# A change to a kernel

A Trainium2 kernel in raw Bass for eight cores. Each change is traced through the code before it is run; then its result is given, and at the end why.

## The inputs

The reference program's inputs, by name, type and shape, before any split over the cores:

~~~text
L0_attn_x: float32 [4, 2048, 2048]
L0_attn_g_norm: float32 [2048]
L0_attn_Wq: float32 [2048, 2048]
L0_attn_Wkv: float32 [2048, 256]
L0_attn_Wout: float32 [2048, 2048]
L0_attn_g_out: float32 [2048]
L0_ffn_w_gate: float32 [8192, 2048]
L0_ffn_w_up: float32 [8192, 2048]
L0_ffn_w_down: float32 [2048, 8192]
~~~

## The kernel

This version passes the check below. Parts that the changes do not touch are left out, as marked.

~~~python
import itertools
import numpy as np
import ml_dtypes
from contextlib import ExitStack
import concourse.bass as bass
import concourse.mybir as mybir
from concourse.bass_utils import run_bass_kernel_spmd
F32 = mybir.dt.float32
BF16 = mybir.dt.bfloat16
I32 = mybir.dt.int32
F8 = mybir.dt.float8e4
AF = mybir.ActivationFunctionType
ALU = mybir.AluOpType
AX = mybir.AxisListType
BF = ml_dtypes.bfloat16
EPS = 1e-5
D, S, SA, I = 2048, 1024, 2048, 8192
DC, H, TT, TA, AC = 16, 16, 8, 16, 64
NSL = 128
SL_A, SL_B, SL_C, SL_D = 32, 28, 64, 24
N1 = SL_A + SL_B + SL_C + SL_D
KD = N1 - NSL
ND = 64 - KD
OT = 26
VALUES_AT = ((), (), (0,), (1,), (2,), (3,), (4, 5), (6,), (7,), (8,), (9,), (10, 11), (12,), (13,), (14,), (15,))
NW, NG, QG = 8, 8, 8
MAGIC = 12582912.0
C_FW = float(np.float32(1.0) / np.float32(np.sqrt(np.float32(I))))
class Seq:
    def __init__(self, sem):
        self.sem, self.n = sem, 0
    def at(self, inst):
        inst.then_inc(self.sem, 1)
        self.n += 1
        return self.n
def build_program():
    nc = bass.Bass("TRN2", target_bir_lowering=False)
    def din(name, shape, dt=F32):
        return nc.dram_tensor(name, list(shape), dt, kind="ExternalInput").ap()
    x_own = din("x_own", [S, D]).rearrange("(t p) d -> t p d", p=128)
    x_oth = din("x_oth", [S, D]).rearrange("(t p) d -> t p d", p=128)
    g_normT = din("g_normT", [128, DC])
# ... lines 43 to 45 left out
    WoutG = din("WoutG", [4, 128, 4, D])
    WgT = din("WgT", [AC, 128, D])
    WuT = din("WuT", [AC, 128, D])
    WdT = din("WdT", [AC, 128, D])
    IDN = din("IDN", [128, 128], BF16)
    IDN32 = din("IDN32", [128, 128], F32)
    H128 = din("H128", [128, 128], BF16)
    H64x2 = din("H64x2", [128, 128], BF16)
    OUT = nc.dram_tensor("OUT", [S, D], F32, kind="ExternalOutput").ap().rearrange(
        "(t p) d -> t p d", p=128)
    s_scr = nc.dram_tensor("s_scr", [S, D], F32).ap().rearrange("(t p) d -> t p d", p=128)
    z1_scr = nc.dram_tensor("z1_scr", [NW, AC, 128, 256], BF16).ap()
    z1_rd = z1_scr.rearrange("w a (z q) f -> w (a z) q f", z=2)
    wd_scr = nc.dram_tensor("wd_scr", [128, AC, D], F8).ap()
    es = ExitStack()
    with es:
        def sbt(nm, shp, dt, st=es):
            return st.enter_context(nc.sbuf_tensor(nm, shp, dt))
        def pst(nm, shp, dt, st=es):
            return st.enter_context(nc.psum_tensor(nm, shp, dt))
        def sem(nm):
            return es.enter_context(nc.semaphore(nm))
        def sems(nm, n):
            return [sem(f"{nm}{i}") for i in range(n)]
        sid = sbt("sid", [128, 128], BF16)
        sh128 = sbt("sh128", [128, 128], BF16)
        sh64 = sbt("sh64", [128, 128], BF16)
        gT = sbt("gT", [128, DC], F32)
        epsB = sbt("epsB", [128, 4], F32)
        mB = sbt("mB", [128, 3], F32)
        thrB = sbt("thrB", [128, 3], F32)
        stats6 = sbt("stats6", [128, 2, 4, 6], F32)
        stats2 = sbt("stats2", [128, 2, 2], F32)
        sqv = sbt("sqv", [128, 2, 2], F32)
        rstd = sbt("rstd", [128, 2, 2], F32)
        nbias = sbt("nbias", [128, 2, 2], F32)
        wsum = sbt("wsum", [128, 3], F32)
        wdabs = sbt("wdabs", [128, AC], F32)
        amaxv = sbt("amaxv", [128, 1], F32)
        sclv = sbt("sclv", [128, 1], F32)
# ... lines 86 to 88 left out
        md128 = sbt("md128", [128, 1], F32)
        zmx = sbt("zmx", [128, NG], F32)
        zm1 = sbt("zm1", [128, 1], F32)
        zt2 = sbt("zt2", [128, NW], F32)
        zr = sbt("zr", [128, 1], F32)
        zsc = sbt("zsc", [128, 2], F32)
        s2md = sbt("s2md", [128, NW], F32)
        fx = ExitStack()
        ones32 = sbt("ones32", [128, 128], F32, fx)
        iaT = sbt("iaT", [128, DC, S], BF16, fx)
        aivB = sbt("aivB", [128, S], F32, fx)
        wraw = sbt("wraw", [128, 4, D], F32, fx)
        ph = ExitStack()
        sid32 = sbt("sid32", [128, 128], F32, ph)
        khT = sbt("khT", [128, SA], BF16, ph)
        vT1 = sbt("vT1", [128, TA, 132], BF16, ph)
        kss = sbt("kss", [128, TA], F32, ph)
        ksc = sbt("ksc", [128, TA], F32, ph)
        wabs = sbt("wabs", [128, NSL], F32, ph)
        ksqd = sbt("ksqd", [128, 128], BF16, ph)
        dg = sbt("dg", [128, 128], F32, ph)
        qss = sbt("qss", [128, 2, 4], F32, ph)
        qsd = sbt("qsd", [128, 2, 4], F32, ph)
        qrc = sbt("qrc", [128, 2, 4], F32, ph)
        avr = sbt("avr", [128, 3, 3], F32, ph)
        pw = ExitStack()
        xaT = sbt("xaT", [128, DC, S], BF16, pw)
# ... lines 116 to 142 left out
        pw.close()
        ph.close()
        pp = ExitStack()
        tp = [pst(f"tp{i}", [128, 1024], BF16, pp) for i in range(2)]
        kvp = pst("kvp", [128, 512], F32, pp)
        ktp = pst("ktp", [128, 1024], BF16, pp)
        qp = [pst(f"qp{i}", [128, 512], F32, pp) for i in range(3)]
        qtp = pst("qtp", [128, 1024], BF16, pp)
        pp.close()
        pp = ExitStack()
        psS = [pst(f"psS{i}", [128, 1024], F32, pp) for i in range(2)]
        pav = [pst(f"pav{i}", [128, 512], F32, pp) for i in range(3)]
        pot = pst("pot", [128, 1024], BF16, pp)
        pp.close()
        pp = ExitStack()
        pwo = [pst(f"pwo{i}", [128, D], F32, pp) for i in range(2)]
        pp.close()
        wsg = sbt("wsg", [128, 2, D], BF16, fx)
        wt = sbt("wt", [128, 2, 2, DC, 128], F8, fx)
        gs = sbt("gs", [128, 2, S], F32, fx)
        sg = sbt("sg", [128, 2, S], F32, fx)
        yv = sbt("yv", [128, S], F32, fx)
        yhi = sbt("yhi", [128, 2, S], BF16, fx)
        ylo = sbt("ylo", [128, 2, S], BF16, fx)
        z1st = sbt("z1st", [128, 2, NW, 2, 128], BF16, fx)
        wdraw = sbt("wdraw", [128, 3, D], F32, fx)
        wdsg = sbt("wdsg", [128, 2, D], BF16, fx)
        wd8s = sbt("wd8s", [128, 2, D], F8, fx)
        fx.close()
        pp = ExitStack()
        pg = pst("pg", [128, 1024], F32, pp)
        pu = pst("pu", [128, 1024], F32, pp)
        pz = pst("pz", [128, 1024], F32, pp)
        pm = pst("pm", [128, 512], F32, pp)
        pp.close()
        ph = ExitStack()
        wd8 = sbt("wd8", [128, AC, D], F8, ph)
        z1r = sbt("z1r", [128, 3, QG, 2, 128], BF16, ph)
        z2 = sbt("z2", [128, NG, 1024], F32, ph)
        qst = sbt("qst", [128, 2, 1024], BF16, ph)
        y2T = sbt("y2T", [128, AC, 128], BF16, ph)
        sil = sbt("sil", [128, 2, 512], F32, ph)
        sx = sbt("sx", [128, 2, 2, 512], F32, ph)
        ph.close()
        pp = ExitStack()
        pd = pst("pd", [128, 2048], F32, pp)
        pzw = [pst(f"pzw{i}", [128, 512], F32, pp) for i in range(2)]
        pt = [pst(f"pt{i}", [128, 1024], BF16, pp) for i in range(2)]
        pp.close()
        stage_end = sem("stage_end")
        vsem, asem = sem("vector_seq"), sem("scalar_seq")
        ld_const, ld_wkv, ld_go = sem("ld_const"), sem("ld_wkv"), sem("ld_go")
# ... lines 195 to 214 left out
        ld_wd, wd_abs, wd_sum, wd_bc, wd_thr = (sems("ld_wd", 3), sem("wd_abs"), sem("wd_sum"), sem("wd_bc"),
                                                sem("wd_thr"))
        wd_sgn, wd_q, st_wd = sem("wd_sgn"), sem("wd_q"), sems("st_wd", 2)
        ld_wd8, ld_z1 = sems("ld_wd8", NG), sems("ld_z1", 3)
        z2_mm, z2_ev, z_q, z_s2 = sem("z2_mm"), sem("z2_ev"), sem("z_q"), sem("z_s2")
        t_tr, t_ev, d_mm, d_silu, d_mul, o_rdy = (sem("t_tr"), sem("t_ev"), sem("d_mm"), sem("d_silu"),
                                                  sem("d_mul"), sem("o_rdy"))
        ld_sx, st_o = sems("ld_sx", 2), sems("st_o", 2)
        def end_stage(eng):
            eng.drain().then_inc(stage_end, 1)
        def begin_stage(eng, k):
            eng.wait_ge(stage_end, 5 * k)
        def wd_items(oc):
            if oc < OT:
                return range(ND * oc // OT, ND * (oc + 1) // OT)
            return range(ND + 64 * (oc - OT - 1) // (62 - OT), ND + 64 * (oc - OT) // (62 - OT)) if OT < oc < 63 else range(0)
        def slabs_a(i):
            return range(SL_A * i // TA, SL_A * (i + 1) // TA)
        def slabs_b(u):
            return range(SL_A + SL_B * u // 32, SL_A + SL_B * (u + 1) // 32)
        def slabs_c(h):
            k0 = SL_A + SL_B
            return range(k0 + SL_C * h // H, k0 + SL_C * (h + 1) // H)
        def slabs_d(t):
            k0 = SL_A + SL_B + SL_C
            return range(k0 + SL_D * t // 7, k0 + SL_D * (t + 1) // 7) if t < 7 else range(0)
        def on_act(k):
            return k < SL_A or k >= SL_A + SL_B + SL_C or (k < SL_A + SL_B and k % 2 == 0)
        act_count = list(itertools.accumulate(int(on_act(k)) for k in range(N1)))
        dve_count = [k + 1 - n for k, n in enumerate(act_count)]
        def slab_out(k):
            return wabs[:, k:k + 1] if k < NSL else wdabs[:, k - NSL:k - NSL + 1]
        def wait_slab_used(eng, k):
            if on_act(k):
                eng.wait_ge(m_act, act_count[k])
            else:
                eng.wait_ge(m_dve, dve_count[k])
        def wait_slab(eng, k):
            eng.wait_ge(ld_ring[k % 4], 16 * (k // 4 + 1))
        def sync_prog(sync):
            def ldslab(k):
                if k >= 4:
                    wait_slab_used(sync, k - 4)
                sync.dma_start(out=wraw[:, k % 4, :], in_=(WgT, WuT, WdT)[k // 64][k % 64]).then_inc(ld_ring[k % 4], 16)
            def ldx(i):
                if i >= 3:
                    if i - 3 < TT:
                        sync.wait_ge(i_q, i - 2)
                    else:
                        sync.wait_ge(xab_rdy, i - 2)
                sync.dma_start(out=xt[:, i % 3, :], in_=x_own[i] if i < TT else x_oth[i - TT]
                               ).then_inc(ld_x[i % 3], 16)
            ldx(0)
# ... lines 268 to 300 left out
            def ldgu(oc):
                for mi, w in enumerate((WgT, WuT)):
                    sl = 2 * mi + oc % 2
                    sync.wait_ge(w_q, 2 * (oc - 2) + mi + 1)
                    sync.dma_start(out=wraw[:, sl, :], in_=w[oc]).then_inc(ld_ring[sl], 16)
            def ldwd(k):
                if k >= 3:
                    if k - 3 < ND:
                        sync.wait_ge(wd_abs, k - 2)
                    else:
                        sync.wait_ge(wd_q, k - 2 - ND)
                sync.dma_start(out=wdraw[:, k % 3, :], in_=WdT[KD + k if k < ND else k - ND]).then_inc(ld_wd[k % 3], 16)
            def stz1(oc):
                sync.wait_ge(z_lo, oc + 1)
                sync.dma_start(out=z1_scr[:, oc, :, :].rearrange("w i f -> i w f"),
                               in_=z1st[:, oc % 2, :, :, :].rearrange("p w h t -> p w (h t)")
                               ).then_inc(st_z1[oc % 2], 16)
            ldwd(0)
            ldwd(1)
            for oc in range(AC):
                if oc + 2 < AC:
                    ldgu(oc + 2)
                for k in wd_items(oc):
                    if k >= ND:
                        j = k - ND
                        sync.wait_ge(wd_q, j + 1)
                        sync.dma_start(out=wd_scr[:, j, :], in_=wd8s[:, j % 2, :]).then_inc(st_wd[j % 2], 16)
                    if k + 2 < ND + 64:
                        ldwd(k + 2)
                if oc:
                    stz1(oc - 1)
            stz1(AC - 1)
            for b in range(2):
                sync.wait_ge(st_wd[b], 16 * 32)
                sync.wait_ge(st_z1[b], 16 * 32)
            end_stage(sync)
            begin_stage(sync, 2)
            def ldz1(m):
                if m >= 3:
                    sync.wait_ge(z2_mm, 2 * (m - 3) + 2)
                sync.dma_start(out=z1r[:, m % 3, :, :, :].rearrange("p q h t -> p q (h t)"),
                               in_=z1_rd[m // NG, :, (m % NG) * QG:(m % NG + 1) * QG, :]).then_inc(ld_z1[m % 3], 16)
            for m in range(NW * NG):
                ldz1(m)
                if 2 <= m < 2 + NG:
                    g = m - 2
                    sync.dma_start(out=wd8[:, g * QG:(g + 1) * QG, :], in_=wd_scr[:, g * QG:(g + 1) * QG, :]
                                   ).then_inc(ld_wd8[g], 16)
        def gpsimd_prog(gpsimd):
            gpsimd.wait_ge(ld_x[0], 16)
            gpsimd.dma_start(out=wkv[:], in_=WkvG).then_inc(ld_wkv, 16)
            for g in range(4):
                if g < 2:
                    gpsimd.wait_ge(xab_rdy, 5 + 5 * g)
                else:
                    gpsimd.wait_ge(q_mm, 8 * (g - 1))
                gpsimd.dma_start(out=wq[:, g % 2, :, :], in_=WqG[g]).then_inc(ld_wq[g % 2], 16)
            gpsimd.wait_ge(q_mm, 32)
            gpsimd.wait_ge(q_trev, 32)
            gpsimd.dma_start(out=goB[:], in_=g_outB).then_inc(ld_go, 16)
            for g in range(4):
                gpsimd.wait_ge(s_exp, TA * (3 * g + 2))
                gpsimd.dma_start(out=wout[:, g * 4:(g + 1) * 4, :], in_=WoutG[g]).then_inc(ld_wo[g], 16)
            end_stage(gpsimd)
            begin_stage(gpsimd, 1)
            end_stage(gpsimd)
            begin_stage(gpsimd, 2)
            def ldsx(n):
                c = slice((n % 4) * 512, (n % 4 + 1) * 512)
                gpsimd.dma_start(out=sx[:, n % 2, 0, :], in_=s_scr[n // 4][:, c]).then_inc(ld_sx[n % 2], 16)
                gpsimd.dma_start(out=sx[:, n % 2, 1, :], in_=x_own[n // 4][:, c]).then_inc(ld_sx[n % 2], 16)
            for b in range(2):
                gpsimd.wait_ge(st_s[b], 16 * (TT // 2))
            ldsx(0)
            ldsx(1)
            for n in range(4 * NW):
                c = slice((n % 4) * 512, (n % 4 + 1) * 512)
                gpsimd.wait_ge(o_rdy, n + 1)
                gpsimd.dma_start(out=OUT[n // 4][:, c], in_=sx[:, n % 2, 1, :]).then_inc(st_o[n % 2], 16)
                if n + 2 < 4 * NW:
                    gpsimd.wait_ge(st_o[n % 2], 16 * (n // 2 + 1))
                    ldsx(n + 2)
            for b in range(2):
                gpsimd.wait_ge(st_o[b], 16 * 2 * NW)
        def tensor_prog(tensor):
            def mm(out, w, x, start, stop, skip=False):
                return tensor.matmul(out, w, x, start=start, stop=stop, skip_group_check=skip)
            tensor.wait_ge(ld_const, 80)
            tensor.wait_ge(ones_rdy, 1)
            tensor.wait_ge(ld_wkv, 16)
            for i in range(TA):
                tensor.wait_ge(xab_rdy, i + 1)
                for g in range(2):
                    if i:
                        if i - 1 < TT:
                            tensor.wait_ge(i_trev, 2 * (i - 1) + g + 1)
                        else:
                            tensor.wait_ge(xtr_ev, 2 * (i - 1) + g + 1)
                    for j in range(8):
# ... lines 400 to 406 left out
                for c in range(DC):
                    lhs = xaT[:, c, i * 128:(i + 1) * 128] if i < TT else xoT[:, i % 2, c, :]
                    t = mm(kvp[:, 0:256], lhs, wkv[:, c, :], c == 0, c == DC - 1)
                t.then_inc(kv_mm, 1)
                tensor.wait_ge(k_ev, i + 1)
# ... lines 412 to 414 left out
                if i < TT:
# ... lines 416 to 423 left out
                    if i:
                        tensor.wait_ge(i_ai, i)
                    mm(qp[0][:, 0:128], ones32[:], dg[:], True, True).then_inc(i_bc, 1)
            def q_transp(u):
                tensor.wait_ge(q_n, u + 1)
                if u:
                    tensor.wait_ge(q_trev, u)
                for j in range(4):
                    t = tensor.transpose(qtp[:, j * 128:(j + 1) * 128], qn[:, u % 3, j * 128:(j + 1) * 128], sid[:])
                t.then_inc(q_tr, 1)
# ... lines 434 to 448 left out
            def scores(n):
                h, kc = n // TA, n % TA
                if n >= 2:
                    tensor.wait_ge(s_exp, n - 1)
                for ns in range(2):
                    t = mm(psS[n % 2][:, ns * 512:(ns + 1) * 512], khT[:, kc * 128:(kc + 1) * 128],
                           qhT[:, h, ns * 512:(ns + 1) * 512], True, True)
                t.then_inc(s_mm, 1)
# ... lines 457 to 470 left out
            def o_transp(h):
                tensor.wait_ge(av_ev, 3 * h + 3)
                if h:
                    tensor.wait_ge(o_trev, h)
                for q in range(TT):
                    t = tensor.transpose(pot[:, q * 128:(q + 1) * 128], oh[:, h % 2, q, :], sid[:])
                t.then_inc(o_tr, 1)
# ... lines 478 to 492 left out
            for t8 in range(TT):
                for c in range(DC):
                    for n in range(4):
                        if c == 0 and t8 >= 2:
                            tensor.wait_ge(w_ev, 4 * (t8 - 2) + n + 1)
                        t = mm(pwo[t8 % 2][:, n * 512:(n + 1) * 512], qhT[:, c, t8 * 128:(t8 + 1) * 128],
                               wout[:, c, n * 512:(n + 1) * 512], c == 0, c == DC - 1)
                t.then_inc(w_mm, 1)
            tensor.wait_ge(m_sum, 1)
            tensor.wait_ge(w_ev, 4 * (TT - 1))
            mm(pwo[0][:, 0:2], ones32[:], wsum[:, 0:2], True, True).then_inc(m_bc, 1)
            end_stage(tensor)
            begin_stage(tensor, 1)
            def chain(oc, mi):
                ps, done = ((pg, g_mm), (pu, u_mm))[mi]
                tensor.wait_ge(w_q, 2 * oc + mi + 1)
                if oc:
                    tensor.wait_ge((g_ev, y_rdy)[mi], oc)
                for c in range(DC):
                    for ns in range(2):
                        t = mm(ps[:, ns * 512:(ns + 1) * 512], wt[:, oc % 2, mi, c, :],
                               iaT[:, c, ns * 512:(ns + 1) * 512], c == 0, c == DC - 1)
                t.then_inc(done, 1)
            def hadamard(oc):
                tensor.wait_ge(y_lo, oc + 1)
                if oc:
                    tensor.wait_ge(z_lo, oc)
                for ns in range(2):
                    cols = slice(ns * 512, (ns + 1) * 512)
                    mm(pz[:, cols], sh128[:], yhi[:, oc % 2, cols], True, False)
                    t = mm(pz[:, cols], sh128[:], ylo[:, oc % 2, cols], False, True)
                t.then_inc(h_mm, 1)
            for oc in range(AC):
                chain(oc, 0)
                if oc > 0:
                    hadamard(oc - 1)
                if oc == OT:
                    tensor.wait_ge(wd_sum, 1)
                    mm(pm[:, 0:1], ones32[:], wsum[:, 2:3], True, True).then_inc(wd_bc, 1)
                chain(oc, 1)
            hadamard(AC - 1)
            end_stage(tensor)
            begin_stage(tensor, 2)
            def second(w, g):
                m = w * NG + g
                tensor.wait_ge(ld_z1[m % 3], 16 * (m // 3 + 1))
                for hb in range(2):
                    if m:
                        tensor.wait_ge(z2_ev, 2 * (m - 1) + hb + 1)
                    for k in range(4):
                        q = hb * 4 + k
                        ps = pzw[hb][:, k * 128:(k + 1) * 128]
                        mm(ps, z1r[:, m % 3, q, 0, :], sh64[:], True, False)
                        t = mm(ps, z1r[:, m % 3, q, 1, :], sh64[:], False, True)
                    t.then_inc(z2_mm, 1)
            def transp(w, g):
                m = w * NG + g
                tensor.wait_ge(z_q, m + 1)
                if m >= 2:
                    tensor.wait_ge(t_ev, m - 1)
                for k in range(QG):
                    t = tensor.transpose(pt[g % 2][:, k * 128:(k + 1) * 128], qst[:, g % 2, k * 128:(k + 1) * 128],
                                         sid[:])
                t.then_inc(t_tr, 1)
            def down(w, g):
                tensor.wait_ge(t_ev, w * NG + g + 1)
                if w == 0:
                    tensor.wait_ge(ld_wd8[g], 16)
                for k in range(QG):
                    q = g * QG + k
                    for n in range(4):
                        if q == 0 and w:
                            tensor.wait_ge(d_silu, 4 * (w - 1) + n + 1)
                        t = mm(pd[:, n * 512:(n + 1) * 512], y2T[:, q, :], wd8[:, q, n * 512:(n + 1) * 512],
                               q == 0, q == AC - 1)
                if g == NG - 1:
                    t.then_inc(d_mm, 1)
            for w in range(-2, NW):
                for g in range(NG):
                    if w >= 0:
                        down(w, g)
                    if 0 <= w + 1 < NW:
                        transp(w + 1, g)
                    if w + 2 < NW:
                        second(w + 2, g)
        def vector_prog(vector):
            vq = Seq(vsem)
            def after(n):
                vector.wait_ge(vsem, n)
            vector.memset(ones32[:], 1.0).then_inc(ones_rdy, 1)
            vector.memset(epsB[:, 0:1], EPS)
            vector.memset(epsB[:, 1:2], EPS * EPS)
            vector.memset(epsB[:, 2:3], 1e-12 / 16.0)
            vector.memset(epsB[:, 3:4], 1e-12 / 4096.0).then_inc(ones_rdy, 1)
            vector.memset(vT1[:, :, 128:129], 1.0)
            vector.wait_ge(ld_const, 80)
            def moments(i):
                p = i % 2
                vector.wait_ge(ld_x[i % 3], 16 * (i // 3 + 1))
                for c in range(4):
                    n = vq.at(vector.bn_stats(stats6[:, p, c, :], xt[:, i % 3, c * 512:(c + 1) * 512]))
                after(n)
                if i >= 2:
                    vector.wait_ge(nb_rdy, i - 1)
                    vector.wait_ge(std_rdy, i - 1)
                vector.bn_aggr(stats2[:, p, :], stats6[:, p, :, :]).then_inc(var_rdy, 1)
            def rscales(i):
                p = i % 2
                vector.wait_ge(std_rdy, i + 1)
                if i >= 2:
                    vector.wait_ge(xab_rdy, i - 1)
                    vector.wait_ge(xn_rdy, min(i - 1, TT))
                after(vq.at(vector.reciprocal(rstd[:, p, :], sqv[:, p, :])))
                vector.tensor_scalar(nbias[:, p, :], rstd[:, p, :], stats2[:, p, 0:1], -1.0, ALU.mult, ALU.mult
                                     ).then_inc(nb_rdy, 1)
# ... lines 608 to 624 left out
            def x_evict(i):
                for g in range(2):
                    dst = xaT[:, g * 8:g * 8 + 8, i * 128:(i + 1) * 128] if i < TT else xoT[:, i % 2, g * 8:g * 8 + 8, :]
                    vector.wait_ge(xtr, 2 * i + g + 1)
                    if i - 2 >= TT:
                        vector.wait_ge(kv_mm, i - 1)
                    vector.tensor_mul(dst, tp[g][:, :].rearrange("p (c t) -> p c t", c=8),
                                      gT[:, g * 8:g * 8 + 8].rearrange("p (c o) -> p c o", o=1).broadcast_to([128, 8, 128])
                                      ).then_inc(xtr_ev, 1)
            def kv_evict(i):
                vector.wait_ge(kv_mm, i + 1)
                vector.wait_ge(xtr, 2 * i + 2)
                vector.tensor_copy(xab[:, i % 2, 0:128], kvp[:, 0:128]).then_inc(k_ev, 1)
                vector.tensor_copy(vT1[:, i, 0:128], kvp[:, 128:256]).then_inc(v_ev, 1)
            def k_evict(i):
                vector.wait_ge(k_tr, i + 1)
                vector.tensor_copy(khT[:, i * 128:(i + 1) * 128], ktp[:, 0:128]).then_inc(k_trev, 1)
            def a_evict(i):
                vector.wait_ge(i_bc, i + 1)
                vector.tensor_copy(aivB[:, i * 128:(i + 1) * 128], qp[0][:, 0:128]).then_inc(i_ai, 1)
# ... lines 645 to 662 left out
            def slab_sum(k):
                wait_slab(vector, k)
                vector.tensor_reduce(slab_out(k), wraw[:, k % 4, :], AX.X, ALU.add, apply_absolute_value=True
                                     ).then_inc(m_dve, 1)
# ... lines 667 to 686 left out
            def o_evict(h):
                vector.wait_ge(o_tr, h + 1)
                vector.tensor_copy(qhT[:, h, :], pot[:, :]).then_inc(o_trev, 1)
# ... lines 690 to 735 left out
            after(vq.at(vector.tensor_scalar(mB[:, 0:2], pwo[0][:, 0:2], 1.0 / (I * D), EPS, ALU.mult, ALU.max)))
            vector.tensor_scalar_mul(thrB[:, 0:2], mB[:, 0:2], 0.5)
            vector.wait_ge(i_ai, TT)
            vector.tensor_scalar_mul(aivB[:], aivB[:], mB[:, 0:1])
# ... lines 740 to 743 left out
            def tern(oc):
                for mi in range(2):
                    sl = 2 * mi + oc % 2
                    vector.wait_ge(w_sgn, 2 * oc + mi + 1)
                    if oc >= 2:
                        vector.wait_ge((g_mm, u_mm)[mi], oc - 1)
                    vector.scalar_tensor_tensor(wt[:, oc % 2, mi, :, :], wraw[:, sl, :], thrB[:, mi:mi + 1],
                                                wsg[:, mi, :], ALU.is_gt, ALU.min, saturate=False).then_inc(w_q, 1)
            def y_low(oc):
                vector.wait_ge(y_hi, oc + 1)
                if oc >= 2:
                    vector.wait_ge(h_mm, oc - 1)
                vector.tensor_sub(ylo[:, oc % 2, :], yv[:], yhi[:, oc % 2, :]).then_inc(y_lo, 1)
            def z_low(oc):
                vector.wait_ge(z_hi, oc + 1)
                if oc >= 2:
                    vector.wait_ge(st_z1[oc % 2], 16 * (oc // 2))
                pzw3 = pz[:, :].rearrange("p (w f) -> p w f", w=NW)
                vector.tensor_sub(z1st[:, oc % 2, :, 1, :], pzw3, z1st[:, oc % 2, :, 0, :]).then_inc(z_lo, 1)
            tern(0)
            for oc in range(AC):
                b = oc % 2
                if oc:
                    y_low(oc - 1)
                if oc + 1 < AC:
                    tern(oc + 1)
                if oc == OT:
                    vector.wait_ge(wd_abs, ND)
                    vector.tensor_reduce(wsum[:, 2:3], wdabs[:], AX.X, ALU.add).then_inc(wd_sum, 1)
                vector.wait_ge(g_mm, oc + 1)
                if oc >= 2:
                    vector.wait_ge(g_silu, oc - 1)
                vector.tensor_mul(gs[:, b, :], pg[:, :], aivB[:]).then_inc(g_ev, 1)
                if oc:
                    z_low(oc - 1)
                if oc == OT:
                    vector.wait_ge(wd_bc, 1)
                    after(vq.at(vector.tensor_scalar(mB[:, 2:3], pm[:, 0:1], 1.0 / (I * D), EPS, ALU.mult, ALU.max)))
                    vector.tensor_scalar_mul(md128[:], mB[:, 2:3], 1.0 / 128.0)
                    vector.tensor_scalar_mul(thrB[:, 2:3], mB[:, 2:3], 0.5).then_inc(wd_thr, 1)
                for k in wd_items(oc):
                    if k >= ND:
                        j = k - ND
                        vector.wait_ge(wd_sgn, j + 1)
                        if j >= 2:
                            vector.wait_ge(st_wd[j % 2], 16 * (j // 2))
                        vector.scalar_tensor_tensor(wd8s[:, j % 2, :], wdraw[:, k % 3, :], thrB[:, 2:3],
                                                    wdsg[:, j % 2, :], ALU.is_gt, ALU.min, saturate=False
                                                    ).then_inc(wd_q, 1)
                vector.wait_ge(u_mm, oc + 1)
                vector.wait_ge(g_silu, oc + 1)
                if oc:
                    vector.wait_ge(y_lo, oc)
                vector.tensor_mul(yv[:], pu[:, :], sg[:, b, :]).then_inc(y_rdy, 1)
            y_low(AC - 1)
            z_low(AC - 1)
            end_stage(vector)
            begin_stage(vector, 2)
            def scales(w):
                after(vq.n)
                after(vq.at(vector.tensor_reduce(zm1[:], zmx[:], AX.X, ALU.max)))
                after(vq.at(vector.tensor_mul(zm1[:], zm1[:], amu[:, w:w + 1])))
                after(vq.at(vector.tensor_scalar_max(zt2[:, w:w + 1], zm1[:], EPS)))
                after(vq.at(vector.reciprocal(zr[:], zt2[:, w:w + 1])))
                vector.tensor_mul(s2md[:, w:w + 1], zt2[:, w:w + 1], md128[:]).then_inc(z_s2, 1)
                after(vq.at(vector.tensor_mul(zsc[:, w % 2:w % 2 + 1], zr[:], amu128[:, w:w + 1])))
            def quant(w, g):
                m = w * NG + g
                after(vq.at(vector.tensor_scalar(z2[:, g, :], z2[:, g, :], zsc[:, w % 2:w % 2 + 1], 127.0,
                                                 ALU.mult, ALU.min)))
                if m >= 2:
                    vector.wait_ge(t_tr, m - 1)
                vector.tensor_scalar(qst[:, g % 2, :], z2[:, g, :], MAGIC, -MAGIC, ALU.add, ALU.add).then_inc(z_q, 1)
            def zmax(w, g):
                vector.wait_ge(z2_ev, 2 * (w * NG + g) + 2)
                vq.at(vector.tensor_reduce(zmx[:, g:g + 1], z2[:, g, :], AX.X, ALU.max, apply_absolute_value=True))
            def residual(n):
                vector.wait_ge(d_silu, n + 1)
                vector.wait_ge(ld_sx[n % 2], 32 * (n // 2 + 1))
                vector.tensor_mul(sx[:, n % 2, 0, :], sx[:, n % 2, 0, :], sil[:, n % 2, :]).then_inc(d_mul, 1)
                vector.wait_ge(d_mul, n + 1)
                vector.tensor_add(sx[:, n % 2, 1, :], sx[:, n % 2, 1, :], sx[:, n % 2, 0, :]).then_inc(o_rdy, 1)
            for w in range(-2, NW + 1):
                if 0 <= w + 1 < NW:
                    scales(w + 1)
                    quant(w + 1, 0)
                for g in range(NG):
                    if 0 <= w + 1 < NW and g + 1 < NG:
                        quant(w + 1, g + 1)
                    if g == NG - 1 and 0 <= w < NW:
                        residual(4 * w)
                        residual(4 * w + 1)
                    if w + 2 < NW:
                        zmax(w + 2, g)
                    if g == 3 and w >= 1:
                        residual(4 * (w - 1) + 2)
                        residual(4 * (w - 1) + 3)
        def scalar_prog(scalar):
            def slab_sum(k, dump):
                wait_slab(scalar, k)
                if k:
                    scalar.wait_ge(m_act, act_count[k] - 1)
                scalar.activation(dump[:], wraw[:, k % 4, :], AF.Abs, accum_out=slab_out(k)).then_inc(m_act, 1)
            def deviation(i):
                p = i % 2
                scalar.wait_ge(var_rdy, i + 1)
                if i >= 2:
                    scalar.wait_ge(nb_rdy, i - 1)
                scalar.activation(sqv[:, p, 0:1], stats2[:, p, 1:2], AF.Sqrt, bias=epsB[:, 0:1])
                scalar.activation(sqv[:, p, 1:2], stats2[:, p, 1:2], AF.Sqrt, bias=epsB[:, 1:2], scale=1.0 + EPS
                                  ).then_inc(std_rdy, 1)
            def normalize(i):
                p, xs = i % 2, xt[:, i % 3, :]
                scalar.wait_ge(nb_rdy, i + 1)
                if i >= 2:
                    scalar.wait_ge(k_tr, i - 1)
                scalar.activation(xab[:, p, :], xs, AF.Identity, bias=nbias[:, p, 1:2], scale=rstd[:, p, 1:2]
                                  ).then_inc(xab_rdy, 1)
                if i < TT:
                    scalar.wait_ge(xab_rdy, i + 1)
                    scalar.activation(xs, xs, AF.Identity, bias=nbias[:, p, 0:1], scale=rstd[:, p, 0:1]
                                      ).then_inc(xn_rdy, 1)
            scalar.wait_ge(ones_rdy, 2)
            deviation(0)
            normalize(0)
            for i in range(TA):
# ... lines 870 to 879 left out
                if i < TT:
                    for g in range(2):
                        scalar.wait_ge(i_tr, 2 * i + g + 1)
                        scalar.copy(iaT[:, g * 8:g * 8 + 8, i * 128:(i + 1) * 128],
                                    tp[g][:, :].rearrange("p (c t) -> p c t", c=8)).then_inc(i_trev, 1)
                for k in ks[1:]:
                    slab_sum(k, dumpA)
            scalar.wait_ge(k_sq, TA)
            scalar.activation(ksc[:], kss[:], AF.Sqrt, bias=epsB[:, 2:3], scale=1.0 / 16.0).then_inc(k_std, 1)
            def q_evict(u):
                hg, tt = u // 8, u % 8
                scalar.wait_ge(q_tr, u + 1)
                scalar.copy(qhT[:, hg * 4:hg * 4 + 4, tt * 128:(tt + 1) * 128],
                            qtp[:, 0:512].rearrange("p (h t) -> p h t", h=4)).then_inc(q_trev, 1)
            for u in range(32):
# ... lines 895 to 922 left out
            for t in range(TT):
# ... lines 924 to 931 left out
                for n in range(4):
                    scalar.activation(sT[:, p, n * 512:(n + 1) * 512], pwo[p][:, n * 512:(n + 1) * 512], AF.Identity,
                                      bias=nbias[:, p, 0:1], scale=rstd[:, p, 0:1]).then_inc(w_ev, 1)
                for k in slabs_d(t):
                    slab_sum(k, dumpD)
            end_stage(scalar)
            begin_stage(scalar, 1)
            def sign(oc):
                for mi in range(2):
                    sl = 2 * mi + oc % 2
                    scalar.wait_ge(ld_ring[sl], 16 * (N1 // 4 + oc // 2 + 1))
                    if oc:
                        scalar.wait_ge(w_q, 2 * (oc - 1) + mi + 1)
                    scalar.activation(wsg[:, mi, :], wraw[:, sl, :], AF.Sign, bias=thrB[:, mi:mi + 1]
                                      ).then_inc(w_sgn, 1)
            def y_high(oc):
                scalar.wait_ge(y_rdy, oc + 1)
                if oc >= 2:
                    scalar.wait_ge(h_mm, oc - 1)
                scalar.copy(yhi[:, oc % 2, :], yv[:]).then_inc(y_hi, 1)
            def z_high(oc):
                scalar.wait_ge(h_mm, oc + 1)
                if oc >= 2:
                    scalar.wait_ge(st_z1[oc % 2], 16 * (oc // 2))
                scalar.copy(z1st[:, oc % 2, :, 0, :], pz[:, :].rearrange("p (w f) -> p w f", w=NW)).then_inc(z_hi, 1)
            sign(0)
            for oc in range(AC):
                if oc:
                    y_high(oc - 1)
                if oc + 1 < AC:
                    sign(oc + 1)
                scalar.wait_ge(g_ev, oc + 1)
                if oc >= 2:
                    scalar.wait_ge(y_rdy, oc - 1)
                scalar.activation(sg[:, oc % 2, :], gs[:, oc % 2, :], AF.Silu).then_inc(g_silu, 1)
                if oc:
                    z_high(oc - 1)
                for k in wd_items(oc):
                    scalar.wait_ge(ld_wd[k % 3], 16 * (k // 3 + 1))
                    if k < ND:
                        if k:
                            scalar.wait_ge(wd_abs, k)
                        scalar.activation(wdsg[:, 0, :], wdraw[:, k % 3, :], AF.Abs, accum_out=wdabs[:, KD + k:KD + k + 1]
                                          ).then_inc(wd_abs, 1)
                    else:
                        j = k - ND
                        if j == 0:
                            scalar.wait_ge(wd_thr, 1)
                            scalar.wait_ge(wd_abs, ND)
                        if j >= 2:
                            scalar.wait_ge(wd_q, j - 1)
                        scalar.activation(wdsg[:, j % 2, :], wdraw[:, k % 3, :], AF.Sign, bias=thrB[:, 2:3]
                                          ).then_inc(wd_sgn, 1)
            y_high(AC - 1)
            z_high(AC - 1)
            end_stage(scalar)
            begin_stage(scalar, 2)
            for w in range(-2, NW):
                for g in range(NG):
                    if g == NG - 1 and w >= 0:
                        scalar.wait_ge(d_mm, w + 1)
                        scalar.wait_ge(z_s2, w + 1)
                        for n in range(4 * w, 4 * w + 4):
                            if n >= 2:
                                scalar.wait_ge(d_mul, n - 1)
                            scalar.activation(sil[:, n % 2, :], pd[:, (n % 4) * 512:(n % 4 + 1) * 512], AF.Silu,
                                              scale=s2md[:, w:w + 1]).then_inc(d_silu, 1)
                    if 0 <= w + 1 < NW:
                        scalar.wait_ge(t_tr, (w + 1) * NG + g + 1)
                        scalar.copy(y2T[:, g * QG:(g + 1) * QG, :], pt[g % 2][:, :].rearrange("p (q t) -> p q t", q=QG)
                                    ).then_inc(t_ev, 1)
                    if w + 2 < NW:
                        for hb in range(2):
                            m = (w + 2) * NG + g
                            scalar.wait_ge(z2_mm, 2 * m + hb + 1)
                            if w + 1 >= 0:
                                scalar.wait_ge(z_q, (w + 1) * NG + g + 1)
                            scalar.copy(z2[:, g, hb * 512:(hb + 1) * 512], pzw[hb][:, :]).then_inc(z2_ev, 1)
        block = es.enter_context(nc.Block())
        block.tensor(tensor_prog)
        block.vector(vector_prog)
        block.scalar(scalar_prog)
        block.gpsimd(gpsimd_prog)
        block.sync(sync_prog)
    return nc
def _hadamard(n):
    h = np.array([[1.0]], dtype=np.float32)
    while h.shape[0] < n:
        h = np.block([[h, h], [h, -h]])
    return h.astype(np.float32)
def _slabs(w):
    w = np.asarray(w, np.float32).reshape(AC, 128, DC, 128)
    return np.ascontiguousarray(w.transpose(0, 3, 2, 1)).reshape(AC, 128, D)
def _down_rows(w):
    w = np.asarray(w, np.float32).reshape(D, AC, 2, 64)
    return np.ascontiguousarray(w.transpose(3, 1, 2, 0)).reshape(64, 128, D)
def kernel(L0_attn_x, L0_attn_g_norm, L0_attn_Wq, L0_attn_Wkv, L0_attn_Wout,
           L0_attn_g_out, L0_ffn_w_gate, L0_ffn_w_up, L0_ffn_w_down):
    X = np.ascontiguousarray(np.asarray(L0_attn_x, dtype=np.float32))
# ... lines 1031 to 1056 left out
    for c in range(8):
        b, hf = c // 2, c % 2
        out[b, hf * half:(hf + 1) * half] = res.results[c]["OUT"]
    return out
~~~

## The check

Each version is built for the chip and then run in the instruction-level simulator with its race detector on. The run must end, and the outputs must be finite and agree with the reference within bounds. A version can fail by a data race, a semaphore race, a deadlock, NaN or inf, wrong values, a read of memory that it has not written, or a refusal by the build. The simulator fills memory that was never written with NaN and refuses most reads of bytes that still belong to an earlier tile. The race detector takes semaphore waits and drains, with what follows from them, as order. Queue order serves between TensorE's matmuls and transposes, except in the row-tile case below; on another engine it does not order a compute instruction's write after an earlier compute instruction's read, whatever the distance. It also counts as data races, when nothing orders them, two engines on one PSUM bank and 32-partition quadrant, reads included; two matmuls from different row tiles of one tiling mode into one bank and quadrant; and two Pool instructions in which different Q7 cores both read or both write the same 16 partitions, the cores being counted from each operand's start partition. A wait on an engine's compute instruction covers its earlier compute instructions. Most reads of SBUF or PSUM bytes last written under another tensor's name are refused, padding included.

## Change 1, to the kernel above

~~~diff
--- before.py
+++ after.py
@@ -24,6 +24,8 @@
 OT = 26
 VALUES_AT = ((), (), (0,), (1,), (2,), (3,), (4, 5), (6,), (7,), (8,), (9,), (10, 11), (12,), (13,), (14,), (15,))
 NW, NG, QG = 8, 8, 8
+NRES = 24
+GRES = NRES // 8
 MAGIC = 12582912.0
 C_FW = float(np.float32(1.0) / np.float32(np.sqrt(np.float32(I))))
 class Seq:
@@ -61,6 +63,8 @@
     with es:
         def sbt(nm, shp, dt, st=es):
             return st.enter_context(nc.sbuf_tensor(nm, shp, dt))
+        def sbt_top(nm, shp, dt, st=es):
+            return st.enter_context(nc.sbuf_tensor(nm, shp, dt, side="right"))
         def pst(nm, shp, dt, st=es):
             return st.enter_context(nc.psum_tensor(nm, shp, dt))
         def sem(nm):
@@ -157,6 +161,7 @@
         pp = ExitStack()
         pwo = [pst(f"pwo{i}", [128, D], F32, pp) for i in range(2)]
         pp.close()
+        wd8k = sbt_top("wd8k", [128, NRES, D], F8)
         wsg = sbt("wsg", [128, 2, D], BF16, fx)
         wt = sbt("wt", [128, 2, 2, DC, 128], F8, fx)
         gs = sbt("gs", [128, 2, S], F32, fx)
@@ -176,7 +181,7 @@
         pm = pst("pm", [128, 512], F32, pp)
         pp.close()
         ph = ExitStack()
-        wd8 = sbt("wd8", [128, AC, D], F8, ph)
+        wd8 = sbt("wd8", [128, AC - NRES, D], F8, ph)
         z1r = sbt("z1r", [128, 3, QG, 2, 128], BF16, ph)
         z2 = sbt("z2", [128, NG, 1024], F32, ph)
         qst = sbt("qst", [128, 2, 1024], BF16, ph)
@@ -323,15 +328,16 @@
                 for k in wd_items(oc):
                     if k >= ND:
                         j = k - ND
-                        sync.wait_ge(wd_q, j + 1)
-                        sync.dma_start(out=wd_scr[:, j, :], in_=wd8s[:, j % 2, :]).then_inc(st_wd[j % 2], 16)
+                        if j >= NRES:
+                            sync.wait_ge(wd_q, j + 1)
+                            sync.dma_start(out=wd_scr[:, j, :], in_=wd8s[:, j % 2, :]).then_inc(st_wd[j % 2], 16)
                     if k + 2 < ND + 64:
                         ldwd(k + 2)
                 if oc:
                     stz1(oc - 1)
             stz1(AC - 1)
             for b in range(2):
-                sync.wait_ge(st_wd[b], 16 * 32)
+                sync.wait_ge(st_wd[b], 16 * (AC - NRES) // 2)
                 sync.wait_ge(st_z1[b], 16 * 32)
             end_stage(sync)
             begin_stage(sync, 2)
@@ -342,10 +348,10 @@
                                in_=z1_rd[m // NG, :, (m % NG) * QG:(m % NG + 1) * QG, :]).then_inc(ld_z1[m % 3], 16)
             for m in range(NW * NG):
                 ldz1(m)
-                if 2 <= m < 2 + NG:
-                    g = m - 2
-                    sync.dma_start(out=wd8[:, g * QG:(g + 1) * QG, :], in_=wd_scr[:, g * QG:(g + 1) * QG, :]
-                                   ).then_inc(ld_wd8[g], 16)
+                if NG - 1 <= m < 2 * NG - 1 - GRES:
+                    g = m - NG + 1 + GRES
+                    sync.dma_start(out=wd8[:, (g - GRES) * QG:(g - GRES + 1) * QG, :],
+                                   in_=wd_scr[:, g * QG:(g + 1) * QG, :]).then_inc(ld_wd8[g], 16)
         def gpsimd_prog(gpsimd):
             gpsimd.wait_ge(ld_x[0], 16)
             gpsimd.dma_start(out=wkv[:], in_=WkvG).then_inc(ld_wkv, 16)
@@ -556,22 +562,39 @@
                 t.then_inc(t_tr, 1)
             def down(w, g):
                 tensor.wait_ge(t_ev, w * NG + g + 1)
-                if w == 0:
+                if w == 0 and g >= GRES:
                     tensor.wait_ge(ld_wd8[g], 16)
                 for k in range(QG):
                     q = g * QG + k
+                    wrow = wd8k[:, q, :] if q < NRES else wd8[:, q - NRES, :]
                     for n in range(4):
                         if q == 0 and w:
                             tensor.wait_ge(d_silu, 4 * (w - 1) + n + 1)
-                        t = mm(pd[:, n * 512:(n + 1) * 512], y2T[:, q, :], wd8[:, q, n * 512:(n + 1) * 512],
+                        t = mm(pd[:, n * 512:(n + 1) * 512], y2T[:, q, :], wrow[:, n * 512:(n + 1) * 512],
                                q == 0, q == AC - 1)
                 if g == NG - 1:
                     t.then_inc(d_mm, 1)
-            for w in range(-2, NW):
+            for g in range(NG):
+                second(0, g)
+            transp(0, 0)
+            transp(0, 1)
+            for g in range(NG):
+                down(0, g)
+                if g < 3:
+                    transp(0, 2 * g + 2)
+                    transp(0, 2 * g + 3)
+                if g < 4:
+                    second(1, 2 * g)
+                    second(1, 2 * g + 1)
+                else:
+                    transp(1, 2 * g - 8)
+                    transp(1, 2 * g - 7)
+                    second(2, 2 * g - 8)
+                    second(2, 2 * g - 7)
+            for w in range(1, NW):
                 for g in range(NG):
-                    if w >= 0:
-                        down(w, g)
-                    if 0 <= w + 1 < NW:
+                    down(w, g)
+                    if w + 1 < NW:
                         transp(w + 1, g)
                     if w + 2 < NW:
                         second(w + 2, g)
@@ -785,9 +808,9 @@
                     if k >= ND:
                         j = k - ND
                         vector.wait_ge(wd_sgn, j + 1)
-                        if j >= 2:
-                            vector.wait_ge(st_wd[j % 2], 16 * (j // 2))
-                        vector.scalar_tensor_tensor(wd8s[:, j % 2, :], wdraw[:, k % 3, :], thrB[:, 2:3],
+                        if j >= NRES + 2:
+                            vector.wait_ge(st_wd[j % 2], 16 * ((j - NRES) // 2))
+                        vector.scalar_tensor_tensor(wd8k[:, j, :] if j < NRES else wd8s[:, j % 2, :], wdraw[:, k % 3, :], thrB[:, 2:3],
                                                     wdsg[:, j % 2, :], ALU.is_gt, ALU.min, saturate=False
                                                     ).then_inc(wd_q, 1)
                 vector.wait_ge(u_mm, oc + 1)
@@ -823,19 +846,37 @@
                 vector.tensor_mul(sx[:, n % 2, 0, :], sx[:, n % 2, 0, :], sil[:, n % 2, :]).then_inc(d_mul, 1)
                 vector.wait_ge(d_mul, n + 1)
                 vector.tensor_add(sx[:, n % 2, 1, :], sx[:, n % 2, 1, :], sx[:, n % 2, 0, :]).then_inc(o_rdy, 1)
-            for w in range(-2, NW + 1):
-                if 0 <= w + 1 < NW:
+            for g in range(NG):
+                zmax(0, g)
+            scales(0)
+            for g in range(NG):
+                quant(0, g)
+            for g in range(NG):
+                zmax(1, g)
+            scales(1)
+            for g in range(0, NG, 2):
+                quant(1, g)
+                quant(1, g + 1)
+                if g:
+                    zmax(2, g - 2)
+                    zmax(2, g - 1)
+            residual(0)
+            residual(1)
+            zmax(2, 6)
+            zmax(2, 7)
+            for w in range(1, NW + 1):
+                if w + 1 < NW:
                     scales(w + 1)
                     quant(w + 1, 0)
                 for g in range(NG):
-                    if 0 <= w + 1 < NW and g + 1 < NG:
+                    if w + 1 < NW and g + 1 < NG:
                         quant(w + 1, g + 1)
-                    if g == NG - 1 and 0 <= w < NW:
+                    if g == NG - 1 and w < NW:
                         residual(4 * w)
                         residual(4 * w + 1)
                     if w + 2 < NW:
                         zmax(w + 2, g)
-                    if g == 3 and w >= 1:
+                    if g == 3:
                         residual(4 * (w - 1) + 2)
                         residual(4 * (w - 1) + 3)
         def scalar_prog(scalar):
@@ -986,27 +1027,51 @@
             z_high(AC - 1)
             end_stage(scalar)
             begin_stage(scalar, 2)
-            for w in range(-2, NW):
+            def silus(w):
+                scalar.wait_ge(d_mm, w + 1)
+                scalar.wait_ge(z_s2, w + 1)
+                for n in range(4 * w, 4 * w + 4):
+                    if n >= 2:
+                        scalar.wait_ge(d_mul, n - 1)
+                    scalar.activation(sil[:, n % 2, :], pd[:, (n % 4) * 512:(n % 4 + 1) * 512], AF.Silu,
+                                      scale=s2md[:, w:w + 1]).then_inc(d_silu, 1)
+            def t_evict(w, g):
+                scalar.wait_ge(t_tr, w * NG + g + 1)
+                scalar.copy(y2T[:, g * QG:(g + 1) * QG, :], pt[g % 2][:, :].rearrange("p (q t) -> p q t", q=QG)
+                            ).then_inc(t_ev, 1)
+            def z_evict(w, g):
+                m = w * NG + g
+                for hb in range(2):
+                    scalar.wait_ge(z2_mm, 2 * m + hb + 1)
+                    if w:
+                        scalar.wait_ge(z_q, m - NG + 1)
+                    scalar.copy(z2[:, g, hb * 512:(hb + 1) * 512], pzw[hb][:, :]).then_inc(z2_ev, 1)
+            for g in range(NG):
+                z_evict(0, g)
+            t_evict(0, 0)
+            t_evict(0, 1)
+            for g in range(NG):
+                if g < 3:
+                    t_evict(0, 2 * g + 2)
+                    t_evict(0, 2 * g + 3)
+                if g < 4:
+                    z_evict(1, 2 * g)
+                    z_evict(1, 2 * g + 1)
+                else:
+                    if g == NG - 1:
+                        silus(0)
+                    t_evict(1, 2 * g - 8)
+                    t_evict(1, 2 * g - 7)
+                    z_evict(2, 2 * g - 8)
+                    z_evict(2, 2 * g - 7)
+            for w in range(1, NW):
                 for g in range(NG):
-                    if g == NG - 1 and w >= 0:
-                        scalar.wait_ge(d_mm, w + 1)
-                        scalar.wait_ge(z_s2, w + 1)
-                        for n in range(4 * w, 4 * w + 4):
-                            if n >= 2:
-                                scalar.wait_ge(d_mul, n - 1)
-                            scalar.activation(sil[:, n % 2, :], pd[:, (n % 4) * 512:(n % 4 + 1) * 512], AF.Silu,
-                                              scale=s2md[:, w:w + 1]).then_inc(d_silu, 1)
-                    if 0 <= w + 1 < NW:
-                        scalar.wait_ge(t_tr, (w + 1) * NG + g + 1)
-                        scalar.copy(y2T[:, g * QG:(g + 1) * QG, :], pt[g % 2][:, :].rearrange("p (q t) -> p q t", q=QG)
-                                    ).then_inc(t_ev, 1)
+                    if g == NG - 1:
+                        silus(w)
+                    if w + 1 < NW:
+                        t_evict(w + 1, g)
                     if w + 2 < NW:
-                        for hb in range(2):
-                            m = (w + 2) * NG + g
-                            scalar.wait_ge(z2_mm, 2 * m + hb + 1)
-                            if w + 1 >= 0:
-                                scalar.wait_ge(z_q, (w + 1) * NG + g + 1)
-                            scalar.copy(z2[:, g, hb * 512:(hb + 1) * 512], pzw[hb][:, :]).then_inc(z2_ev, 1)
+                        z_evict(w + 2, g)
         block = es.enter_context(nc.Block())
         block.tensor(tensor_prog)
         block.vector(vector_prog)
~~~

### Trace

1. The hunks in order.
 - Constants: `NRES = 24`, `GRES = 3`.
 - `sbt_top`, an allocator with `side="right"`.
 - `wd8k` [128, 24, 2048] F8, held in `es`, allocated from the right just before `wsg`.
 - `wd8` shrinks from 64 to 40 rows.
 - sync stage 1: no store and no `wd_q` wait for j < 24; the final `st_wd` count changes.
 - sync stage 2: `wd8` loads move to m = 7..11, for g = 3..7.
 - tensor: `down` picks `wd8k` or `wd8`; windows 0 and 1 get a new order of `second`, `transp`, `down`.
 - vector stage 1: output `wd8k` or `wd8s`, with a new `st_wd` wait. Stage 2: new order of `zmax`, `scales`, `quant`, `residual`.
 - scalar stage 2: helpers `silus`, `t_evict`, `z_evict`, in a matching new order.

2. Space in stage 2. Before: `wd8` 131072 + `z1r` 12288 + `z2` 32768 + `qst` 4096 + `y2T` 16384 + `sil` 4096 + `sx` 8192 = 208896, plus the `es` tensors. After: `wd8` 81920 and `wd8k` 49152, again 131072. The sum is unchanged.

3. Space in stage 1, in bytes. `ones32` 512, `iaT` 32768, `aivB` 4096, `wraw` 32768: 70144. `wsg` 8192, `wt` 8192, `gs` 8192, `sg` 8192, `yv` 4096, `yhi` 4096, `ylo` 4096, `z1st` 8192, `wdraw` 24576, `wdsg` 8192, `wd8s` 4096: 90112. Together 160256; with `wd8k` 209408. The Trainium skill's SBUF page gives about 208 KiB usable, which leaves about 3,400 for `es`. Printed `es` tensors: three of 256, `gT` 64, `stats6` 192, `wdabs` 256 and seventeen of at most 32, about 1824 with padding to 32. Three declaration lines are left out, with about 1,600 bytes available. The visible uses of `amu` and `amu128` are [128, 8] columns, 32 bytes each. Stage 1 exceeds the already fitting stage 2 by only 512 bytes. The total fits unless the unseen lines are large.

4. Do the bytes of `wd8k` have an earlier user? They lie at the top, where stage 0 had buffers now closed. The first write is the vector's `scalar_tensor_tensor` at oc = 28 or so, after `begin_stage(vector, 1)`, so all stage 0 engine work precedes it. A stage 0 DMA still reading a buffer there would not be covered by the drains. The one that stands out is the store from `sT`, whose `st_s` gpsimd waits for only in stage 2. The placing of `sT` and sync's stage 0 waits are in left-out lines. Before the change, stage 2 buffers covered the whole span up to the top; only the last 8192 bytes (`sx`) were written by gpsimd after that wait, and `sT` is larger, since `sT[:, p, ...]` holds two rows of 2048 elements. So an order on that store before stage 2 exists; whether it is already there at stage 1 is not traced here.

5. Who writes `wd8k` before it is read? ND = 64 − 20 = 44, and items with k ≥ 44 give j = 0..63; j = 0..23 go to `wd8k[:, j, :]`. The tensor reads `wd8k[:, q, :]` for q < 24 in stage 2, after `begin_stage(tensor, 2)`, and the vector's drain comes before that. Every byte is written under its own name. The operands keep partition 0 and F8, so the instruction forms are legal as before.

6. The `st_wd` counts. Stores exist for j = 24..63, 20 per slot; sync waits `16 * (AC - NRES) // 2` = 320 = 16·20. Vector: j = 24 and 25 are the first users of the `wd8s` slots and need no wait. j = 26 waits slot 0 for 16·(2//2) = 16, store 24. j = 27 waits slot 1 for 16, store 25. j = 63 waits slot 1 for 16·19, whose 19th store is 61. Store j+2 follows `wd_q`, which follows that wait, so two stores never share a semaphore in flight.

7. Does dropping sync's `wd_q` wait for j < 24 expose `wdraw`? `ldwd(k + 2)` overwrites the slot of k − 1 and waits `wd_q` ≥ (k+2) − 2 − 44 = j, which covers item j − 1. That wait remains inside `ldwd`.

8. The `wd8` loads. m = 7 gives g = 3 to rows 0..7; m = 11 gives g = 7 to rows 32..39. `down` reads row q − 24, from 0 to 39, and waits `ld_wd8[g]` for g = 3..7 in window 0. `ldz1(11)` before the last load waits `z2_mm` ≥ 18, which is `second(1, 0)`, issued after `down(0, 0)` and well before `down(0, 7)`. No cycle forms. The scratch was stored and awaited by sync before `end_stage`.

9. Window 0 start. Tensor runs `second(0, 0..7)` against `z_evict(0, 0..7)`; the vector takes eight `zmax`, `scales(0)`, then `quant(0, 0..7)`. `quant(0, 2)` needs `t_tr` 1 and `quant(0, 7)` needs 6, from `transp(0, 5)`. Tensor: `transp(0, 0)`, `transp(0, 1)`, `down(0, 0)` on `t_ev` 1, `transp(0, 2)` on `z_q` 3 and `t_ev` 1, `transp(0, 3)`, then `second(1, 0)`, `second(1, 1)`. The latter needs `z_evict(1, 0)`, which follows `t_evict(0, 3)` on scalar and wants `z_q` ≥ 1. All are reachable.

10. Middle trip, g = 1..3. `transp(0, 4)` wants `z_q` 5, and `quant(0, 4)` wants `t_tr` 3: met. `transp(0, 7)` wants `z_q` 8, and `quant(0, 7)` wants `t_tr` 6: met. At g = 3 `second(1, 6)` and `second(1, 7)` need only evictions that want `z_q` ≤ 8. Then `zmax(1, 7)` wants `z2_ev` 32, met by `z_evict(1, 7)`, and `scales(1)` runs.

11. Trip g = 4..7. `transp(1, 0)` wants `z_q` 9; `quant(1, 0)` wants `t_tr` 7: met. Vector runs `quant(1, 2)` and `quant(1, 3)` on `t_tr` 9 and 10, then `zmax(2, 0)` and `zmax(2, 1)`, fed by `z_evict(2, 0)` and `z_evict(2, 1)` in scalar's g = 4 trip. Tensor's g = 5 transposes want `z_q` 11 and 12, produced before those `zmax`. At g = 7 scalar runs `silus(0)` after `down(0, 7)`; n = 2 and 3 want `d_mul` 1 and 2. Before `residual(0)` the vector needs only `zmax(2, 5)`, evicted in scalar's g = 6 trip. It places `residual(0)`, `residual(1)` before `zmax(2, 6)`, so scalar gets through to `z_evict(2, 6)`. Moving these after `zmax(2, 6)` would have closed a cycle; the printed order does not.

12. Reuse of `y2T`. `t_evict(1, c)` follows `transp(1, c)`. Tensor issues chunks 2g−8 and 2g−7 after `down(0, g)`, and 2g − 7 ≤ g for g ≤ 7. The Trainium skill's TensorE page says MATMULs complete in program order, so `t_tr` covers the reads of the old chunk.

13. Reuse of `z2`, `zmx`, `zsc`. `z_evict(w, g)` waits `z_q` ≥ m − 7, the old chunk's last read. `zmax(1, 0)` rewrites `zmx` after `scales(0)` waited for its reduce. `scales(2)` rewrites `zsc` column 0 after every first `quant(0)` operation was awaited. Quantize's in-place write follows `after(vq.n)` in `scales`, which covers all the `zmax` reads.

14. PSUM banks. `pt`: `transp` m waits `t_ev` m − 1, the eviction of m − 2. `pzw[hb]`: `second` waits the prior half's `z2_ev`. `pd` bank n: `down(1, 0)` waits `d_silu` n + 1 before its first write there, so scalar reads another bank meanwhile.

15. Handover to w = 1. `second(2, ·)`, `transp(1, ·)` and `zmax(2, ·)` are all issued, which is the old loop's state. `residual(2)` and `residual(3)` fall at w = 1, g = 3, before `silus(1)` asks `d_mul` ≥ 3. The tail w = 8 runs `residual(30)` and `residual(31)`.

16. Forecast: a pass is expected. The riskiest new access is the vector's write of `wd8k` over old stage 0 bytes, closed for engines by `begin_stage(vector, 1)`; its read is closed by `begin_stage(tensor, 2)`. What remains is a data race with an unseen stage 0 store, or a lack of space from the unseen declarations; neither is shown by the printed lines.

Verdict before the run: it passes the check (chance of passing: 83 in 100).

### Result

The version passed the check. It also gave the right result on a Trainium2 chip.

## Why change 1 passed

A near version deadlocked:

~~~text
DeadlockException: Deadlock detected!
simulate(): machine quiescent with 5 timeline(s) still parked — deadlock:
  Core 0: DVE waits for ACT, ACT waits for PE, PE waits for DVE.
  Core 0: DVE is stuck at I-17056 (EventSemaphore, just before kernel.py:842): z2_ev (Sem205) is 32 and must be >= 34. ACT I-20483 (TensorCopy, kernel.py:1046) would add 1, but comes 4 instructions after I-20479, where ACT is stuck; 95 more instructions would add to it.
[cut]
~~~

From that version to this one:

~~~diff
--- before.py
+++ after.py
@@ -855,8 +855,10 @@
                 zmax(1, g)
             scales(1)
-            for g in range(NG):
+            for g in range(0, NG, 2):
                 quant(1, g)
-                if g < 6:
-                    zmax(2, g)
+                quant(1, g + 1)
+                if g:
+                    zmax(2, g - 2)
+                    zmax(2, g - 1)
             residual(0)
             residual(1)
~~~

It holds because the vector queue offers four chunks of window 1, `quant(1, 0)` to `quant(1, 3)`, before it asks for anything of window 2. For trips 4 to 7 the tensor queue issues `transp(1, 2 * g - 8)` and `transp(1, 2 * g - 7)` before either `second(2, …)`. The scalar queue likewise runs both `t_evict(1, …)` before `z_evict(2, …)`. So, for even `g`, `quant(1, g)` and `quant(1, g + 1)` must both precede `zmax(2, g)`. The passing loop steps by two, and places `zmax(2, g - 2)`, `zmax(2, g - 1)` one pair later.

The near version ran `quant(1, 0)`, then `zmax(2, 0)`. That `zmax` waits for 2·16 + 2 = 34 on `z2_ev`, which stood at 32, as the message says. ACT's I-20483 fits the first copy of `z_evict(2, 0)`. The wait four instructions earlier fits `t_evict(1, 1)`, needing `t_tr` 10. That comes from `transp(1, 1)`, which needs `z_q` 10 from `quant(1, 1)`, queued behind the stuck `zmax`. The message gives the DVE, ACT, PE cycle and the `z2_ev` value; the ACT and PE waits are likely, read from the code. The deciding rule is from the code: each queue blocks at its own wait, so the orders of paired producers and consumers must not close a cycle of waits.

The trace in hindsight. The forecast was right. Step 11 decided it: it put `quant(1, 2)` and `quant(1, 3)` before `zmax(2, 0)`, and its values (`z_q` 9, `t_tr` 7, 9 and 10) recount correctly.

Step 4 is off by one in "at oc = 28 or so": `wd_items(27)` already holds k = 44, so j = 0 is written at oc = 27, still after `begin_stage(vector, 1)`. Its "So an order on that store before stage 2 exists" was a guess on left-out lines. Its premise that stage 2 buffers covered "the whole span up to the top" is not shown either: by the counts of steps 2 and 3, 208896 + 1824 bytes leave up to about 2,100 below about 212,800, less the unseen declarations.

Step 3 left three declarations uncounted; the built version settles the space. The pass also settles, for the checker, the doubt over old stage 0 bytes under `wd8k`. Step 16 named that write as the riskiest access, while the order closed in step 11 was the nearer danger.

To carry over. When queue orders are regrouped into pairs on some engines, walk the first pair on every engine and check that no engine asks for the next window's data before it has issued both items the others consume first.
